# A change to a kernel

A Trainium2 kernel in raw Bass. Each change is traced through the code before it is run; then its result is given, and at the end why.

## The inputs

From the reference program:

~~~python
kernel_name = 'mk_gnn_ffn_d1_gnn_r8_17f448'
~~~

The reference program's inputs, by name, type and shape:

~~~text
x: float32 [6250, 256]
src: int32 [206250]
dst: int32 [206250]
edge_attr_64: float32 [206250, 64]
L0_gnn_Wq: float32 [256, 256]
L0_gnn_bq: float32 [256]
L0_gnn_Wk: float32 [256, 256]
L0_gnn_bk: float32 [256]
L0_gnn_Wv: float32 [256, 256]
L0_gnn_bv: float32 [256]
L0_gnn_We: float32 [256, 64]
L0_gnn_Wskip: float32 [256, 256]
L0_gnn_bskip: float32 [256]
L0_gnn_Wbeta: float32 [1, 768]
L0_gnn_ln1_g: float32 [256]
L0_gnn_ln1_b: float32 [256]
L0_gnn_ln2_g: float32 [256]
L0_gnn_ln2_b: float32 [256]
L0_gnn_W1: float32 [1024, 256]
L0_gnn_b1: float32 [1024]
L0_gnn_W2: float32 [256, 1024]
L0_gnn_b2: float32 [256]
L0_ffn_sW1: float32 [256, 256]
L0_ffn_sb1: float32 [256]
L0_ffn_sW2: float32 [256, 128]
L0_ffn_sb2: float32 [128]
L0_ffn_sW3: float32 [128, 256]
L0_ffn_sb3: float32 [256]
L0_ffn_eW1: float32 [4, 256, 128]
L0_ffn_eb1: float32 [4, 128]
L0_ffn_eW2: float32 [4, 128, 64]
L0_ffn_eb2: float32 [4, 64]
L0_ffn_eW3: float32 [4, 64, 256]
L0_ffn_eb3: float32 [4, 256]
L0_ffn_gW: float32 [256, 4]
L0_ffn_gb: float32 [4]
~~~

## The kernel

This version passes the check below. Parts that the changes do not touch are left out, as marked.

~~~python
from contextlib import ExitStack
import numpy as np
import concourse.bass as bass
from concourse import mybir
F32 = mybir.dt.float32
I32 = mybir.dt.int32
U32 = mybir.dt.uint32
ALU = mybir.AluOpType
ACT = mybir.ActivationFunctionType
AX = mybir.AxisListType
P = 128
BIG = 1.0e30
# ... lines 13 to 22 left out
def build(nc, a, out):
    N = out.shape[0]
    D = a["x"].shape[1]
    NP = a["x"].shape[0]
    NB = NP // P
    H = 8
    C = D // H
    DE = a["edge_attr"].shape[1]
    GN = P // H
    GB = P // GN
    NG = NB * GB
    T = a["tiles"]
    CH = T * P
    E = a["edges"]
    NCH = a["dst"].shape[0] // P
    KD = D // P
    CW = C + 1
    SCALE = 1.0 / float(np.sqrt(C))
    SLOTS = 4
    W7 = 7 if NB % 7 == 0 else 1
    N7 = NB // W7
    HID = a["W1T"].shape[1]
    KH = HID // P
    NE = a["gW"].shape[1]
    EH2 = a["eW2"].shape[2]
    ON = GN // 2
    NO = 2 * NG
    OW = CH // 2
    TO = T // 2
    HP = P // 2
    SW = OW + HP
    KB = SW // P
    HR = P // C
    assert T == 5 and KB * P == SW and DE == HP
    KV = 2 * D
    FP = KV + DE
    BLK = DE
    ZW = P + DE
    K3 = DE + GN
    BC = -(-(NO + 1) // P)
# ... lines 63 to 68 stand in the diff
    xn_v = xn_d.rearrange("(b p) d -> p b d", p=P)
    kv_v = kv_d.rearrange("(b p) d -> p b d", p=P)
    q_v = q_d.rearrange("k p n -> p k n")
    dst_rows = a["dst"].rearrange("(r c) -> r c", c=P)
    top = ExitStack()
    def sem(name):
        return top.enter_context(nc.semaphore(name))
# ... lines 76 to 82 left out
    with top:
        def sbt(stack, name, shape, dt=F32):
            return stack.enter_context(nc.sbuf_tensor(name, shape, dt))
        def pst(stack, name, shape, dt=F32):
            return stack.enter_context(nc.psum_tensor(name, shape, dt))
        ident = sbt(top, "ident", [P, P])
        U = sbt(top, "U", [P, NB, H * CW])
        passes = sbt(top, "passes", [1, 1], I32)
        offs = sbt(top, "offs", [1, NO + 2 * GB], I32)
        consts_ready = sem("consts_ready")
        mid = ExitStack()
        with mid:
            seln = sbt(mid, "seln", [P, GN])
# ... lines 96 to 101 left out
            with ExitStack() as s1:
# ... lines 103 to 114 left out
                Wkv = sbt(s1, "Wkv", [P, KD, KV])
                bkv = sbt(s1, "bkv", [P, KV])
                bq = sbt(s1, "bq", [P, KD])
                bqs = sbt(s1, "bqs", [P, KD])
                firsts = sbt(s1, "firsts", [P, NCH], I32)
# ... lines 120 to 123 left out
                rowi = sbt(s1, "rowi", [P, BC], I32)
                drow = sbt(s1, "drow", [P, BC, P], I32)
                cnt2 = sbt(s1, "cnt2", [P, BC])
                starti = sbt(s1, "starti", [P, BC], I32)
                srow = sbt(s1, "srow", [1, BC * P], I32)
# ... lines 129 to 133 left out
                pkv = [pst(s1, f"pkv{i}", [P, KV]) for i in range(3)]
# ... lines 135 to 141 left out
                xn_stored = [sem(f"xn_stored{i}") for i in range(2)]
                q_stored = [sem(f"q_stored{i}") for i in range(2)]
                kv_stored = [sem(f"kv_stored{i}") for i in range(2)]
# ... lines 145 to 151 stand in the diff
                with nc.Block() as block:
                    @block.sync
                    def _(sp):
                        sp.dma_start(firsts[:, :], a["dst_first"].partition_broadcast(P)).then_inc(first_landed, 16)
                        for i in range(N7):
                            sp.dma_start(U[:, i * W7:(i + 1) * W7, 0:D], x_d[:, i * W7:(i + 1) * W7, :]).then_inc(x_landed[i], 16)
                        sp.dma_start(bk_d.rearrange("(d o) -> d o", o=1), a["W3"][:, DE:DE + 1]).then_inc(bk_stored, 16)
# ... lines 159 to 161 left out
                        wv = a["WvT"].rearrange("(k p) c -> p k c", p=P)
                        for at, v0, v1 in ((2, 0, 1), (5, 1, 2), (6, 2, 4)):
# ... lines 164 to 169 stand in the diff
                                         ).then_inc(bias_landed, 16)
                        sp.wait_ge(wep_cleared, 1)
                        for c in range(KD):
                            sp.dma_start(WeP[c * DE:(c + 1) * DE, :, c * C:(c + 1) * C],
                                         a["WeT"][:, c * P:(c + 1) * P].rearrange("p (h c) -> p h c", h=HR)).then_inc(wep_landed, 16)
# ... lines 175 to 193 left out
                        for i in range(2):
                            n = len(range(i, N7, 2))
                            if n:
                                sp.wait_ge(xn_stored[i], 16 * n)
# ... lines 198 to 203 stand in the diff
                        pool.iota(rowi[:, :], pattern=[[ON * P, BC]], base=0, channel_multiplier=ON).then_inc(bval_ready, 1)
                        pool.wait_ge(consts_ready, 1)
                        pool.affine_select(out=ident[:, :], in_=ident[:, :], compare_op=ALU.not_equal, fill=1.0,
                                           base=0, pattern=[[-1, P]], channel_multiplier=1).then_inc(consts_ready, 1)
                        pool.memset(WeP[:, :, :], 0.0).then_inc(wep_cleared, 1)
                        pool.wait_ge(rowi_ready, 1)
                        for c in range(BC):
                            pool.indirect_dma_start(
                                out=drow[:, c, :], out_offset=None, in_=dst_rows,
                                in_offset=bass.IndirectOffsetOnAxis(ap=rowi[:, c:c + 1], axis=0),
# ... lines 214 to 222 left out
                        for c in range(KD):
                            for o in range(2):
                                for n in range(ON):
                                    chp.step(pool.affine_select(
                                        out=selh[:, c * HR:(c + 1) * HR], in_=selh[:, c * HR:(c + 1) * HR],
                                        compare_op=ALU.not_equal, fill=1.0, base=-(c * HP + o * C + n),
# ... lines 229 to 238 left out
                        for i in range(2):
                            chp.step(pool.memset(G3[i][:, :, :, :], 0.0))
                            for o in range(2):
                                for h in range(HR):
                                    g3 = G3[i][:, :, :, :].rearrange("p c (g o) r -> p (c g) o r", o=2)[:, :, o, h * ON:(h + 1) * ON]
                                    chp.step(pool.affine_select(out=g3, in_=g3, compare_op=ALU.not_equal, fill=-BIG, base=-(DE + o * ON),
                                                                pattern=[[0, KD * HP // GN], [-1, ON]], channel_multiplier=1))
                        pool.sem_inc(sel_ready, 1)
# ... lines 247 to 252 left out
                    def _(dve):
# ... lines 254 to 273 left out
                        dve.sem_inc(rowi_ready, 1)
                        dve.wait_ge(tiles_seen, NB)
                        mean_and_var(dve, ch, stats, mean, var, D)
                        dve.sem_inc(stats_done, 1)
# ... lines 278 to 316 left out
                    def _(act):
                        ch = Chain(act, "act1")
                        act.wait_ge(wv_landed, 48)
                        for f in range(KD):
                            act.wait_ge(tp_filled, f + 1)
                            act.activation(Wkv[:, f, 0:6 * BLK].rearrange("p (o c) -> p o c", c=3 * BLK)[:, :, 0:P],
                                           tp[f % 2][:, 0:KD * P].rearrange("p (o c) -> p o c", c=P), ACT.Copy).then_inc(tp_emptied, 1)
# ... lines 324 to 328 left out
                        def transposed(i, j):
                            n = WKT + i * W7 + j
                            act.wait_ge(tp_filled, n + 1)
                            act.activation(xT[i % 2][:, :, j * P:(j + 1) * P], tp[n % 2][:, 0:KD * P].rearrange(
                                "p (k n) -> p k n", n=P), ACT.Copy).then_inc(tp_emptied, 1)
# ... lines 334 to 348 left out
                    def _(pe):
# ... lines 350 to 355 left out
                        def transpose_rows(i, j):
# ... lines 357 to 359 left out
                            for c in range(KD):
                                t = pe.transpose(tp[n % 2][:, c * P:(c + 1) * P], xs[i % 2][:, j, c * P:(c + 1) * P], ident[:, :])
# ... lines 362 to 385 left out
                                if i + 1 < N7:
                                    transpose_rows(i + 1, j)
# ... lines 388 to 394 stand in the diff
                Pw = sbt(s2, "Pw", [P, SW])
                PT = sbt(s2, "PT", [P, KB, P])
                Zs = sbt(s2, "Zs", [P, ZW])
                outT = sbt(s2, "outT", [P, KD, 2, HP])
                zeaT = sbt(s2, "zeaT", [P, HR, 2, HP])
                nM = sbt(s2, "nM", [P, NB, GB])
                nMo = sbt(s2, "nMo", [P, GB])
                nMn = sbt(s2, "nMn", [P, GB])
                nmx = sbt(s2, "nmx", [P, GB])
                dM = sbt(s2, "dM", [P, GB])
                corr = sbt(s2, "corr", [P, GB])
                lsum = sbt(s2, "lsum", [P, GB])
                cdiag = sbt(s2, "cdiag", [P, GB, GN])
                ldiag = sbt(s2, "ldiag", [P, GB, GN])
                We = sbt(s2, "We", [P, KD, DE])
                Utmp = sbt(s2, "Utmp", [P, H, CW])
                ring = [pst(s2, f"ring{i}", [P, 4 * P]) for i in range(2)]
                pS = pst(s2, "pS", [P, 4 * P])
                pPT = pst(s2, "pPT", [P, 4 * P])
                pZ = pst(s2, "pZ", [P, 4 * P])
                pZv = pst(s2, "pZv", [P, 4 * P])
                pZe = pst(s2, "pZe", [P, 4 * P])
                pM = pst(s2, "pM", [P, 4 * P])
                HB = GB // 2
                PAIRS = [(t, min(t + 2, T)) for t in range(0, T, 2)]
                RB = len(PAIRS) * GB
                RING0 = 2 * len(PAIRS)
                assert RB % 2 == 0 and GB == 2 * SLOTS and len(PAIRS) == KB
                we_landed = sem("we_landed")
                qb_landed = [sem(f"qb_landed{i}") for i in range(2)]
# ... lines 425 to 434 stand in the diff
                g3_filled, g3_emptied = sem("g3_filled"), sem("g3_emptied")
                s_done, max_done, p_done = sem("s_done"), sem("max_done"), sem("p_done")
                pt_filled, pt_emptied = sem("pt_filled"), sem("pt_emptied")
                z_out, zt_filled, copied = sem("z_out"), sem("zt_filled"), sem("copied")
                dM_done, corr_done, cdiag_done, proj_done, merged = (
                    sem("dM_done"), sem("corr_done"), sem("cdiag_done"), sem("proj_done"), sem("merged"))
                blank = sem("blank")
                def long_loop(eng):
                    longest = eng.value_load(passes[0:1, 0:1], min_val=1, max_val=E)
                    return longest, eng.Fori(0, longest, OW)
                def blocks_done(eng, longest):
                    return eng.snap(((longest + (OW - 1)) // OW) * NB)
# ... lines 447 to 473 stand in the diff
                            _, at = nc.values_load_multi_w_load_instructions(
                                offs[0:1, bass.ds(first, n)], engines=[mybir.EngineType.SP], min_val=0, max_val=E,
                                skip_runtime_bounds_check_because="clamped to E by the vector engine")
                            return at
                        at = starts(0, 6)
                        for j in range(2):
                            load_indices(at[2 * j], at[2 * j + 1], j)
                        for i in range(2):
                            load_q(i, i * HP)
                        sp.dma_start(We[:, :, :], a["W3"].rearrange("(k p) f -> p k f", p=P)[:, :, 0:DE]).then_inc(we_landed, 16)
                        for j in range(2):
                            load_edges(at[2 * j], at[2 * j + 1], j)
                        load_indices(at[4], at[5], 2)
                        longest, loop = long_loop(sp)
                        with loop as e0:
                            ps = e0 // OW
                            sp.wait_ge(pass_ready, ps + 1)
                            sp.sem_inc(load_turns, 1)
                            with sp.Fori(0, NB) as b:
                                it = sp.snap(ps * NB + b)
                                for j in range(GB):
                                    if j % HB == 0:
                                        at = starts(b * (2 * GB) + 2 * (j + 2), 2 * (HB + 1))
                                        sp.wait_ge(qh_ready[j // HB], it * KD + KD)
                                        sp.sem_inc(load_turns, 1)
                                        load_q(j // HB, (b + 1) * P + (j // HB) * HP)
                                    k = 2 * (j % HB)
                                    sp.wait_ge(slot_free, it * GB + (j + 3))
                                    sp.sem_inc(load_turns, 1)
                                    load_edges(at[k], at[k + 1], j + 2)
                                    load_indices(at[k + 2], at[k + 3], j + 3)
# ... lines 505 to 524 stand in the diff
                            ps = e0 // OW
                            with pool.Fori(0, NB) as b:
                                it = pool.snap(ps * NB + b)
# ... lines 528 to 535 stand in the diff
                    def _(dve):
                        ch = Chain(dve, "dve2")
                        dve.sem_inc(slot_free, SLOTS)
                        for o in range(2):
                            for c in range(KD):
                                r = c * HP + o * C
                                dve.memset(pS[r:r + C, (1 - o) * OW:(1 - o) * OW + HP], -BIG).then_inc(blank, 1)
                        dve.memset(pZv[:, :], 0.0).then_inc(blank, 1)
                        dve.memset(pZe[0:DE, :], 0.0).then_inc(blank, 1)
# ... lines 545 to 547 left out
                        ch.step(dve.memset(ldiag[:, :, :], 0.0))
                        dve.sem_inc(cdiag_done, 1)
                        ch.step(dve.memset(nM[:, :, :], FLOOR))
# ... lines 551 to 556 stand in the diff
                                              ALU.not_equal).then_inc(neq_done, 1)
                        def maximum(j, value):
                            dve.wait_ge(s_done, value)
                            ch.step(dve.tensor_reduce(nmx[:, j:j + 1], pS[:, 0:SW], AX.X, ALU.max, negate=True))
                            dve.tensor_tensor(nMn[:, j:j + 1], nmx[:, j:j + 1], nMo[:, j:j + 1], ALU.min).then_inc(max_done, 1)
                        def pt_out(value):
                            dve.wait_ge(pt_filled, value)
                            dve.tensor_copy(PT[:, :, :], pPT[:, 0:SW].rearrange("p (t r) -> p t r", r=P)).then_inc(pt_emptied, 1)
                        def spread(half, value):
                            dve.wait_ge(qb_landed[half], value)
                            for c in range(KD):
                                dve.tensor_tensor(
                                    qh[half][:, c, :, :].rearrange("p x (h n) -> p x h n", n=ON),
                                    qb[half][:, c, :].rearrange("p (x n) -> p x n", n=ON)[:, :, None, :].to_broadcast([P, HP // ON, HR, ON]),
                                    hmask[:, None, :, None].to_broadcast([P, HP // ON, HR, ON]), ALU.mult).then_inc(qh_ready[half], 1)
                        def halves_out(half, value):
                            dve.wait_ge(zt_filled, value)
# ... lines 574 to 577 left out
                            for c in range(KD):
                                m = dve.tensor_copy(zeaT[c * DE:(c + 1) * DE, :, half, :].rearrange("p h (x n) -> p x h n", n=ON),
                                                    pZe[0:DE, :].rearrange("p (c x h n) -> p c x h n", c=KD, h=HR, n=ON)[:, c, :, :, :])
                            m.then_inc(copied, 1)
                        def merge(block, value):
                            dve.wait_ge(proj_done, value)
                            Ub = U[:, block, :].rearrange("p a (h c) -> p (a h) c", c=CW)
                            ch.step(dve.tensor_tensor(Utmp[:, :, :], Ub,
                                                      pM[:, H * CW:H * CW + H][:, :, None].to_broadcast([P, H, CW]), ALU.mult))
                            ch.step(dve.tensor_tensor(Ub, Utmp[:, :, :],
                                                      pM[:, 0:H * CW].rearrange("p (h c) -> p h c", c=CW), ALU.add))
                            dve.sem_inc(merged, 1)
                        def diagonal(dst, col):
                            return dve.tensor_tensor(dst[:, :, :], col[:, :, None].to_broadcast([P, GB, GN]),
# ... lines 592 to 597 stand in the diff
                        maximum(0, 1)
                        pt_out(1)
                        base = ch.n
                        BATCH = GB + 5
                        longest, loop = long_loop(dve)
                        with loop as e0:
                            ps = e0 // OW
                            pbase = ps * (NB * BATCH + 2)
                            with dve.Fori(0, NB) as b:
                                it = dve.snap(ps * NB + b)
                                nb = dve.snap((b + 1) % NB)
# ... lines 609 to 616 stand in the diff
                                        ch.step(diagonal(ldiag, lsum))
                                        dve.wait_ge(max_done, it * GB + GB)
                                        dve.tensor_sub(dM[:, :], nMn[:, :], nMo[:, :]).then_inc(dM_done, 1)
                                        ch.step(dve.tensor_copy(nM[:, bass.ds(b, 1), :].rearrange("p a g -> p (a g)"), nMn[:, :]))
# ... lines 621 to 626 stand in the diff
                                        halves_out(0, it * GB + (HB + 1))
# ... lines 628 to 633 stand in the diff
                            ch.base, ch.n = pbase + NB * BATCH + base, 0
                            ch.step(dve.tensor_scalar(offs[:, 0:NO], offs[:, 0:NO], float(OW), float(E), ALU.add, ALU.min))
                            ch.step(dve.tensor_scalar(offs[:, NO:NO + 2 * GB], offs[:, 0:2 * GB], float(OW), float(E), ALU.add, ALU.min))
                            dve.sem_inc(pass_ready, 1)
# ... lines 638 to 640 left out
                        merge(slice(NB - 1, NB), it + 1)
                    @block.scalar
                    def _(act):
                        def ft_out(j, q, n, value):
                            t0, t1 = PAIRS[q]
                            w = (t1 - t0) * P
                            act.wait_ge(ring_filled, value)
                            act.activation(FT[j % 2][:, :, t0 * P:t1 * P], ring[n % 2][:, 0:KD * w].rearrange("p (k e) -> p k e", e=w),
                                           ACT.Copy).then_inc(ring_emptied, 1)
                        def weights(j, value):
# ... lines 651 to 656 stand in the diff
                                           ).then_inc(g3_emptied, 1)
                        act.sem_inc(z_out, 1)
                        g3_out(0, 1)
                        n = 0
                        for j in range(2):
                            for q in range(len(PAIRS)):
# ... lines 663 to 668 stand in the diff
                            with act.Fori(0, NB) as b:
# ... lines 670 to 675 stand in the diff
                                        if q == 0:
# ... lines 677 to 686 stand in the diff
                    @block.tensor
                    def _(pe):
                        def g3(half):
                            for c in range(KD):
                                m = pe.matmul(pM[0:DE, c * HR * HP:(c + 1) * HR * HP], We[:, c, :],
                                              qh[half][:, c, :, :].rearrange("p x r -> p (x r)"), start=True, stop=True)
                            m.then_inc(g3_filled, 1)
                        def ft(j, q, n):
                            t0, t1 = PAIRS[q]
                            w = (t1 - t0) * P
                            for t in range(t0, t1):
                                for k in range(KD):
                                    m = pe.transpose(ring[n % 2][:, k * w + (t - t0) * P:k * w + (t - t0 + 1) * P],
                                                     F[j][:, t, k * 3 * BLK:k * 3 * BLK + P], ident[:, :])
                            m.then_inc(ring_filled, 1)
                        def scores(j, s):
                            half, g = j // HB, (j % HB) * 2
                            for x in range(2):
                                for c in range(KD):
                                    for o in range(2):
                                        r = c * HP + o * C
                                        rows, cols = slice(r, r + C), slice(o * HP, o * HP + OW)
                                        if x == 0:
                                            m = pe.matmul(pS[rows, cols], qh[half][:, c, g + o, :],
                                                          FT[j % 2][:, c, o * OW:(o + 1) * OW], start=True, stop=False)
                                        else:
                                            m = pe.matmul(pS[rows, cols], G3[half][0:K3, c, g + o, :],
                                                          F3[s][0:K3, o * OW:(o + 1) * OW], start=False, stop=True)
                            m.then_inc(s_done, 1)
                        def pt():
                            for t in range(KB):
                                m = pe.transpose(pPT[:, t * P:(t + 1) * P], Pw[:, t * P:(t + 1) * P], ident[:, :])
                            m.then_inc(pt_filled, 1)
                        def z_part(s, t):
                            for c in range(KD):
                                for o in range(2):
                                    rows = slice(c * HP + o * C, c * HP + (o + 1) * C)
                                    blocks = F[s][:, o * TO + t, :].rearrange("p (x d) -> p x d", d=BLK)
                                    f = blocks[:, 2:9:3, :] if c == 0 else blocks[:, 6:9, :]
# ... lines 726 to 731 stand in the diff
                            pe.transpose(pZe[0:DE, :].rearrange("p (c r) -> p c r", c=KD)[:, :, g], Zs[:, P:ZW], ident[:, :]).then_inc(zt_filled, 1)
                        def project():
                            byhead = pM[:, 0:H * CW].rearrange("p (h c) -> p h c", c=CW)
                            pairs = pM[:, 0:H * CW].rearrange("p (k h c) -> p k h c", k=KD, c=CW)
                            for c in range(KD):
                                pe.matmul(byhead[:, c * HR:(c + 1) * HR, 0:C], outT[:, c, :, :].rearrange("p a n -> p (a n)"),
                                          ident[:, :].rearrange("p (h c) -> p h c", c=C), start=(c == 0), stop=False)
                            for h in range(HR):
                                pe.matmul(pairs[:, :, h, 0:C], zeaT[:, h, :, :].rearrange("p a n -> p (a n)"), WeP[:, h, :].rearrange("p (k c) -> p k c", k=KD),
                                          start=False, stop=False)
                            pe.matmul(byhead[:, :, C], ldiag[:, :, :].rearrange("p g n -> p (g n)"), selh[:, :], start=False, stop=False)
                            pe.matmul(pM[:, H * CW:H * CW + H], cdiag[:, :, :].rearrange("p g n -> p (g n)"), selh[:, :],
                                      start=False, stop=True).then_inc(proj_done, 1)
                        pe.sem_inc(zt_filled, 1)
                        pe.wait_ge(we_landed, 16)
                        pe.wait_ge(qh_ready[0], KD)
                        g3(0)
                        n = 0
                        for j in range(2):
                            pe.wait_ge(gathered[j], 16 * T)
# ... lines 752 to 756 left out
                        pe.wait_ge(ring_emptied, n)
                        pe.wait_ge(neq_done, 1)
# ... lines 759 to 764 stand in the diff
                        with loop as e0:
                            ps = e0 // OW
                            with pe.Fori(0, NB) as b:
                                it = pe.snap(ps * NB + b)
                                rb = pe.snap(it * RB + RING0)
                                for j in range(GB):
                                    m = j * len(PAIRS)
                                    s, s2 = j % SLOTS, (j + 2) % SLOTS
                                    if j % HB == HB - 1:
                                        pe.wait_ge(g3_emptied, it * 2 + (2 if j < HB else 3))
                                    pe.wait_ge(ring_emptied, rb + m)
# ... lines 776 to 783 stand in the diff
                                        if t == KB - 1:
                                            z.then_inc(slot_free, 1)
                                        if t == 0:
# ... lines 787 to 813 stand in the diff
            W = W7
            xnb = sbt(s3, "xnb", [P, W, D])
            xb = sbt(s3, "xb", [P, W, D])
            ob = sbt(s3, "ob", [P, W, D])
# ... lines 818 to 885 left out
            with nc.Block() as block:
                @block.sync
                def _(sp):
# ... lines 889 to 915 left out
                    for dst, src in loads[:NW3S]:
                        sp.dma_start(dst, src).then_inc(ws_landed, 16)
                    sp.dma_start(xnb[:, :, :], xn_v[:, 0:W, :]).then_inc(xn_landed, 16)
                    for dst, src in loads[NW3S:]:
                        sp.dma_start(dst, src).then_inc(w3_landed, 16)
                    sp.dma_start(xb[:, :, :], x_d[:, 0:W, :]).then_inc(xb_landed, 16)
                    if N7 > 1:
                        with sp.Fori(1, N7) as i:
                            sp.wait_ge(xn_used, i)
                            sp.dma_start(xnb[:, :, :], xn_v[:, bass.ds(i * W, W), :]).then_inc(xn_landed, 16)
                            sp.wait_ge(x_used, i)
                            sp.dma_start(xb[:, :, :], x_d[:, bass.ds(i * W, W), :]).then_inc(xb_landed, 16)
                @block.gpsimd
                def _(pool):
# ... lines 930 to 933 left out
                    pool.sem_inc(out_free, 1)
                    if N7 > 1:
                        with pool.Fori(0, N7 - 1) as i:
                            pool.wait_ge(out_ready, i + 1)
                            pool.sem_inc(store_turns, 1)
# ... lines 939 to 941 left out
                            pool.sem_inc(out_free, 1)
# ... lines 943 to 953 left out
                def _(dve):
                    ch = Chain(dve, "dve3")
                    dve.sem_inc(nat_emptied, 1)
# ... lines 957 to 963 left out
                    with dve.Fori(0, N7) as i:
# ... lines 965 to 969 left out
                        def layernorm(dst, src, t0, t1):
# ... lines 971 to 974 left out
                            dve.sem_inc(var_ready, 1)
# ... lines 976 to 981 left out
                        def after_attention(p, t0, t1):
# ... lines 983 to 995 left out
                            if p == NPT - 1:
                                dve.sem_inc(xn_used, 1)
# ... lines 998 to 1002 left out
                        def after_ffn(p, t0, t1):
# ... lines 1004 to 1014 left out
                            if p == NPT - 1:
                                dve.sem_inc(x_used, 1)
# ... lines 1017 to 1082 left out
                        dve.sem_inc(out_ready, 1)
                        assert ch.n == DVE3 * NPT + DVE3_STEP, ch.n
                @block.scalar
                def _(act):
                    act.sem_inc(tr_emptied, 1)
                    act.sem_inc(hid_emptied, 1)
                    act.wait_ge(rows_set, 2)
                    with act.Fori(0, N7) as i:
                        hid_i = act.snap(i * HIDN)
                        hn = [0]
                        def transposed(r, p):
                            for j in range(*parts[p]):
                                act.wait_ge(tr_filled, i * (3 * W) + (r * W + j + 1))
                                act.activation(rT[:, :, j * P:(j + 1) * P], tr[j % 2][:, 0:KD * P].rearrange(
                                    "p (k n) -> p k n", n=P), ACT.Copy).then_inc(tr_emptied, 1)
# ... lines 1098 to 1113 left out
                        def hidden(dst, func, bias, w, rws=P):
# ... lines 1115 to 1117 left out
                            act.activation(dst, hid[n % 2][0:rws, 0:w], func, bias=bias).then_inc(hid_emptied, 1)
# ... lines 1119 to 1161 left out
                def _(pe):
                    pe.wait_ge(ws_landed, 16 * NW3S)
                    pe.wait_ge(rows_set, 2)
                    with pe.Fori(0, N7) as i:
# ... lines 1166 to 1205 left out
                        for p, (t0, t1) in enumerate(parts):
# ... lines 1207 to 1225 left out
                            for j in range(t1 - t0):
                                cols = slice(j * P, (j + 1) * P)
# ... lines 1228 to 1233 left out
def kernel(**inputs):
# ... lines 1235 to 1237 left out
    N, D = g["x"].shape
    E, DE = g["edge_attr_64"].shape
    NP = -(-N // P) * P
    tiles = -(-int(E * 16 * 1.1) // (N * P))
    CH = tiles * P
    EP = -(-(E + CH) // P) * P
    x = np.zeros((NP, D), np.float32)
    x[:N] = g["x"]
    src = np.zeros(EP, np.int32)
    src[:E] = g["src"]
    dst = np.full(EP, 1 << 20, np.int32)
# ... lines 1249 to 1251 left out
    def T(w):
        return np.ascontiguousarray(np.swapaxes(w, -1, -2))
    def cols(v):
# ... lines 1255 to 1280 left out
~~~

## The check

Each version is built for the chip and then run in the instruction-level simulator with its race detector on. The run must end, and the outputs must be finite and agree with the reference within bounds. A version can fail by a data race, a semaphore race, a deadlock, NaN or inf, wrong values, a read of memory that it has not written, or a refusal by the build. The simulator fills memory that was never written with NaN and refuses most reads of bytes that still belong to an earlier tile. The race detector takes semaphore waits and drains, with what follows from them, as order. Queue order serves between TensorE's matmuls and transposes, except in the row-tile case below; on another engine it does not order a compute instruction's write after an earlier compute instruction's read, whatever the distance. It also counts as data races, when nothing orders them, two engines on one PSUM bank and 32-partition quadrant, reads included; two matmuls from different row tiles of one tiling mode into one bank and quadrant; and two Pool instructions in which different Q7 cores both read or both write the same 16 partitions, the cores being counted from each operand's start partition. A wait on an engine's compute instruction covers its earlier compute instructions. Most reads of SBUF or PSUM bytes last written under another tensor's name are refused, padding included.

## Change 1, to the kernel above

~~~diff
--- before.py
+++ after.py
@@ -63,6 +63,7 @@
     xn_d = nc.dram_tensor("xn_rows", [NP, D], F32, kind="Internal").ap()
     kv_d = nc.dram_tensor("kv_rows", [NP, KV], F32, kind="Internal").ap()
     q_d = nc.dram_tensor("q_cols", [KD, P, NP + P], F32, kind="Internal").ap()
+    src_d = nc.dram_tensor("src_front", [HP + a["src"].shape[0]], I32, kind="Internal").ap()
     bk_d = nc.dram_tensor("bk_row", [D], F32, kind="Internal").ap()
     bound_d = nc.dram_tensor("bounds", [BC * P], I32, kind="Internal").ap()
     x_d = a["x"].rearrange("(b p) d -> p b d", p=P)
@@ -145,7 +146,7 @@
                 tp_filled, tp_emptied, q_filled, q_emptied = sem("tp_f"), sem("tp_e"), sem("q_f"), sem("q_e")
                 kv_filled, kv_emptied = sem("kv_f"), sem("kv_e")
                 bval_ready, rowi_ready, start_ready = sem("bval_r"), sem("rowi_r"), sem("start_r")
-                wep_cleared, wep_landed = sem("wep_cleared"), sem("wep_landed")
+                wep_cleared, wep_landed, src_stored = sem("wep_cleared"), sem("wep_landed"), sem("src_stored")
                 q_steps = [(h0, min(4, W7 - h0)) for h0 in range(0, W7, 4)]
                 Q7 = len(q_steps) * KD
                 WKT = 2
@@ -164,6 +165,8 @@
                             sp.dma_start(Wkv[:, :, at * BLK:(at + v1 - v0) * BLK], wv[:, :, v0 * BLK:v1 * BLK]).then_inc(wv_landed, 16)
                             sp.dma_start(bkv[:, at * BLK:(at + v1 - v0) * BLK], a["bv"][v0 * BLK:v1 * BLK].partition_broadcast(P)
                                          ).then_inc(bias_landed, 16)
+                        sp.dma_start(src_d[HP:], a["src"]).then_inc(src_stored, 16)
+                        sp.dma_start(src_d[0:HP], a["src"][0:HP]).then_inc(src_stored, 16)
                         sp.wait_ge(bk_stored, 16)
                         for o in range(KD):
                             sp.dma_start(bkv[:, o * 3 * BLK:o * 3 * BLK + P], bk_d[o * P:(o + 1) * P].partition_broadcast(P)
@@ -198,6 +201,7 @@
                                 sp.wait_ge(q_stored[i], 16 * (n + (i == 0)))
                                 sp.wait_ge(kv_stored[i], 16 * n)
                         sp.wait_ge(wep_landed, 16 * KD)
+                        sp.wait_ge(src_stored, 32)
                     @block.gpsimd
                     def _(pool):
                         pool.memset(ident[:, :], 0.0).then_inc(consts_ready, 1)
@@ -388,7 +392,7 @@
             with ExitStack() as s2:
                 F = [sbt(s2, f"F{i}", [P, T, FP]) for i in range(SLOTS)]
                 F3 = [sbt(s2, f"F3{i}", [P, CH]) for i in range(SLOTS)]
-                srci = [sbt(s2, f"srci{i}", [P, T], I32) for i in range(GB)]
+                srci = [sbt(s2, f"srci{i}", [P, 2 * KB], I32) for i in range(GB)]
                 FT = [sbt(s2, f"FT{i}", [P, KD, CH]) for i in range(2)]
                 qb = [sbt(s2, f"qb{i}", [P, KD, HP]) for i in range(2)]
                 qh = [sbt(s2, f"qh{i}", [P, KD, HP // ON, C]) for i in range(2)]
@@ -425,10 +429,10 @@
                 qh_ready = [sem(f"qh_ready{i}") for i in range(2)]
                 idx_landed = [sem(f"idx_landed{i}") for i in range(GB)]
                 f3_landed = [sem(f"f3_landed{i}") for i in range(SLOTS)]
-                ea_landed = [sem(f"ea_landed{i}") for i in range(SLOTS)]
                 gathered = [sem(f"gathered{i}") for i in range(SLOTS)]
-                IDX, F3N, EAN = 64, 64, 64
-                slot_free = sem("slot_free")
+                IDX, F3N = 32, 64
+                slot_free, idx_ready = sem("slot_free"), sem("idx_ready")
+                ea_filled, ea_emptied, ea_turns = sem("ea_filled"), sem("ea_emptied"), sem("ea_turns")
                 load_turns, gather_turns = sem("load_turns"), sem("gather_turns")
                 neq_done, pass_ready = sem("neq_done"), sem("pass_ready")
                 ring_filled, ring_emptied = sem("ring_filled"), sem("ring_emptied")
@@ -447,27 +451,18 @@
                 with nc.Block() as block:
                     @block.sync
                     def _(sp):
-                        src_t, dst_t, ea_t = a["src"][TO * P:], a["dst"], a["edge_attr"][TO * P:, :]
-                        src_b, ea_b = a["src"][HP:], a["edge_attr"][HP:, :]
+                        src_t = src_d[HP:]
                         def load_indices(oa, ob, j):
                             s, done = srci[j % GB], idx_landed[j % GB]
-                            sp.dma_start(s[:, 0:TO], a["src"][bass.ds(oa, TO * P)].rearrange("(t p) -> p t", p=P)).then_inc(done, 16)
-                            sp.dma_start(s[0:HP, TO:TO + 1], src_t[bass.ds(oa, HP)].rearrange("(p t) -> p t", t=1)).then_inc(done, 16)
-                            sp.dma_start(s[HP:P, TO:TO + 1], a["src"][bass.ds(ob, HP)].rearrange("(p t) -> p t", t=1)).then_inc(done, 16)
-                            sp.dma_start(s[:, TO + 1:T], src_b[bass.ds(ob, TO * P)].rearrange("(t p) -> p t", p=P)).then_inc(done, 16)
+                            sp.dma_start(s[:, 0:KB], src_t[bass.ds(oa, KB * P)].rearrange("(t p) -> p t", p=P)).then_inc(done, 16)
+                            sp.dma_start(s[:, KB:2 * KB], src_d[bass.ds(ob, KB * P)].rearrange("(t p) -> p t", p=P)).then_inc(done, 16)
                         def load_edges(oa, ob, j):
                             s = j % SLOTS
                             for o, at in enumerate((oa, ob)):
                                 cols = slice(o * OW, (o + 1) * OW)
-                                sp.dma_start(F3[s][DE:K3, cols].bitcast(I32), dst_t[bass.ds(at, OW)].partition_broadcast(GN)
+                                sp.dma_start(F3[s][DE:K3, cols].bitcast(I32), a["dst"][bass.ds(at, OW)].partition_broadcast(GN)
                                              ).then_inc(f3_landed[s], 16)
                                 sp.dma_start(F3[s][0:DE, cols], a["edge_attrT"][:, bass.ds(at, OW)]).then_inc(f3_landed[s], 16)
-                            sp.dma_start(F[s][:, 0:TO, KV:FP], a["edge_attr"][bass.ds(oa, TO * P), :].rearrange("(t p) d -> p t d", p=P)
-                                         ).then_inc(ea_landed[s], 16)
-                            sp.dma_start(F[s][0:HP, TO, KV:FP], ea_t[bass.ds(oa, HP), :]).then_inc(ea_landed[s], 16)
-                            sp.dma_start(F[s][HP:P, TO, KV:FP], a["edge_attr"][bass.ds(ob, HP), :]).then_inc(ea_landed[s], 16)
-                            sp.dma_start(F[s][:, TO + 1:T, KV:FP], ea_b[bass.ds(ob, TO * P), :].rearrange("(t p) d -> p t d", p=P)
-                                         ).then_inc(ea_landed[s], 16)
                         def load_q(half, first):
                             sp.dma_start(qb[half][:, :, :], q_v[:, :, bass.ds(first, HP)]).then_inc(qb_landed[half], 16)
                         def starts(first, n):
@@ -505,20 +500,18 @@
                             done = sp.snap(ps * NB + NB)
                             sp.wait_ge(idx_landed[2], done * IDX + IDX)
                             sp.sem_inc(load_turns, 1)
-                            for s in range(2):
-                                sp.wait_ge(ea_landed[s], done * (2 * EAN) + EAN)
-                                sp.sem_inc(load_turns, 1)
                     @block.gpsimd
                     def _(pool):
                         def gather(j):
                             s = j % SLOTS
                             for t in range(T):
+                                col = t if t < KB else t + 1
                                 pool.indirect_dma_start(
                                     out=F[s][:, t, 0:KV], out_offset=None, in_=kv_d,
-                                    in_offset=bass.IndirectOffsetOnAxis(ap=srci[j % GB][:, t:t + 1], axis=0),
+                                    in_offset=bass.IndirectOffsetOnAxis(ap=srci[j % GB][:, col:col + 1], axis=0),
                                 ).then_inc(gathered[s], 16)
                         for j in range(2):
-                            pool.wait_ge(idx_landed[j], IDX)
+                            pool.wait_ge(idx_ready, j + 1)
                             gather(j)
                         longest, loop = long_loop(pool)
                         with loop as e0:
@@ -528,8 +521,7 @@
                                 for j in range(GB):
                                     pool.wait_ge(slot_free, it * GB + (j + 3))
                                     pool.sem_inc(gather_turns, 1)
-                                    first = 1 if j + 2 < GB else 2
-                                    pool.wait_ge(idx_landed[(j + 2) % GB], it * IDX + IDX * first)
+                                    pool.wait_ge(idx_ready, it * GB + (j + 3))
                                     pool.sem_inc(gather_turns, 1)
                                     gather(j + 2)
                     @block.vector
@@ -551,6 +543,11 @@
                         ch.step(dve.tensor_scalar(offs[:, NO:NO + 2 * GB], offs[:, 0:2 * GB], float(OW), float(E), ALU.add, ALU.min))
                         dve.sem_inc(pass_ready, 1)
                         dve.wait_ge(blank, 8)
+                        def join_indices(j, value):
+                            dve.wait_ge(idx_landed[j], value)
+                            dve.tensor_copy(srci[j][HP:P, KB - 1:KB], srci[j][HP:P, KB:KB + 1]).then_inc(idx_ready, 1)
+                        for j in range(2):
+                            join_indices(j, IDX)
                         def neq(j, c, value):
                             dve.wait_ge(f3_landed[j], value)
                             dve.tensor_scalar(F3[j][DE:K3, :], F3[j][DE:K3, :].bitcast(I32), nid[DE:K3, c], None,
@@ -592,6 +589,7 @@
                                                      seln[:, None, :].to_broadcast([P, GB, GN]), ALU.mult)
                         for i in range(2):
                             spread(i, 16)
+                        join_indices(2, IDX)
                         ch.step(dve.tensor_copy(nMo[:, :], nM[:, 0, :]))
                         for j in range(2):
                             neq(j, slice(j, j + 1), F3N)
@@ -609,8 +607,6 @@
                                 pb = dve.snap((b + (NB - 1)) % NB)
                                 ch.base, ch.n = dve.snap(pbase + b * BATCH + base), 0
                                 for j in range(GB):
-                                    if j == 1:
-                                        merge(bass.ds(pb, 1), it + 1)
                                     neq((j + 2) % SLOTS, bass.ds(b * GB + (j + 2), 1), it * (2 * F3N) + F3N * ((j + 2) // SLOTS + 1))
                                     if j == GB - 1:
                                         dve.wait_ge(p_done, it * GB + GB)
@@ -621,6 +617,8 @@
                                         dve.wait_ge(dM_done, it + 1)
                                         ch.step(dve.tensor_copy(nMo[:, :], nM[:, bass.ds(nb, 1), :].rearrange("p a g -> p (a g)")))
                                     maximum((j + 1) % GB, it * GB + (j + 2))
+                                    if j == 1:
+                                        merge(bass.ds(pb, 1), it + 1)
                                     if j == 0:
                                         halves_out(1, it * GB + 1)
                                     if j == HB:
@@ -628,6 +626,7 @@
                                     if j % HB == HB - 1:
                                         spread(j // HB, it * 16 + 32)
                                     pt_out(it * GB + (j + 2))
+                                    join_indices((j + 3) % GB, it * IDX + IDX * (1 if j + 3 < GB else 2))
                                 dve.wait_ge(corr_done, it + 1)
                                 diagonal(cdiag, corr).then_inc(cdiag_done, 1)
                                 assert ch.n == BATCH, ch.n
@@ -651,6 +650,10 @@
                             act.wait_ge(max_done, value)
                             act.activation(Pw[:, :], pS[:, 0:SW], ACT.Exp, bias=nMn[:, j:j + 1],
                                            accum_out=lsum[:, j:j + 1]).then_inc(p_done, 1)
+                        def ea_out(s, value):
+                            act.wait_ge(ea_filled, value)
+                            act.activation(F[s][:, :, KV:FP], pM[:, 0:T * DE].rearrange("p (t d) -> p t d", d=DE), ACT.Copy
+                                           ).then_inc(ea_emptied, 1)
                         def g3_out(half, value):
                             act.wait_ge(g3_filled, value)
                             act.activation(G3[half][0:DE, :, :, :].rearrange("p c x r -> p (c x r)"), pM[0:DE, :], ACT.Copy
@@ -663,6 +666,7 @@
                                 ft_out(j, q, n, n + 1)
                                 n += 1
                         weights(0, 1)
+                        ea_out(0, 1)
                         longest, loop = long_loop(act)
                         with loop as e0:
                             ps = e0 // OW
@@ -670,6 +674,10 @@
                                 it = act.snap(ps * NB + b)
                                 rb = act.snap(it * RB + RING0)
                                 for j in range(GB):
+                                    if j == 2:
+                                        g3_out(1, it * 2 + 2)
+                                    if j == 5:
+                                        g3_out(0, it * 2 + 3)
                                     for q in range(len(PAIRS)):
                                         m = j * len(PAIRS) + q
                                         ft_out(j, q, RING0 + m, rb + (m + 1))
@@ -677,10 +685,7 @@
                                             weights((j + 1) % GB, it * GB + (j + 2))
                                     act.wait_ge(slot_free, it * GB + (SLOTS + j + 1))
                                     act.activation(Zs[:, :], pZ[:, 0:ZW], ACT.Copy).then_inc(z_out, 1)
-                                    if j == 2:
-                                        g3_out(1, it * 2 + 2)
-                                    if j == 5:
-                                        g3_out(0, it * 2 + 3)
+                                    ea_out((j + 1) % SLOTS, it * GB + (j + 2))
                                     if j == GB - 1:
                                         act.wait_ge(dM_done, it + 1)
                                         act.activation(corr[:, :], dM[:, :], ACT.Exp).then_inc(corr_done, 1)
@@ -726,6 +731,10 @@
                                     m = pe.matmul(pZ[rows, 0:ZW].rearrange("p (x d) -> p x d", d=BLK), PT[:, t, rows], f,
                                                   start=(t == 0), stop=(t == KB - 1))
                             return m
+                        def ea_rows(s):
+                            for t in range(T):
+                                m = pe.transpose(pM[:, t * DE:(t + 1) * DE], F3[s][0:DE, t * P:(t + 1) * P], ident[0:DE, 0:DE])
+                            m.then_inc(ea_filled, 1)
                         def zt(j):
                             g = slice((j % HB) * HP, (j % HB + 1) * HP)
                             pe.transpose(pZv[:, :].rearrange("p (c r) -> p c r", c=KD)[:, :, g], Zs[:, 0:P], ident[:, :])
@@ -759,6 +768,7 @@
                         pe.wait_ge(g3_emptied, 1)
                         pe.wait_ge(blank, 8)
                         scores(0, 0)
+                        ea_rows(0)
                         pe.wait_ge(p_done, 1)
                         pt()
                         longest, loop = long_loop(pe)
@@ -776,8 +786,17 @@
                                     pe.wait_ge(neq_done, it * GB + (j + 2))
                                     pe.wait_ge(p_done, it * GB + (j + 1))
                                     scores((j + 1) % GB, (j + 1) % SLOTS)
+                                    pe.wait_ge(ea_emptied, it * GB + (j + 1))
+                                    if j == 1:
+                                        pe.wait_ge(cdiag_done, it + 1)
+                                        project()
+                                    if j == 2:
+                                        pe.wait_ge(qh_ready[1], it * KD + KD)
+                                        g3(1)
+                                    if j == 5:
+                                        pe.wait_ge(qh_ready[0], it * KD + 2 * KD)
+                                        g3(0)
                                     pe.wait_ge(pt_emptied, it * GB + (j + 1))
-                                    pe.wait_ge(ea_landed[s], it * (2 * EAN) + EAN * (j // SLOTS + 1))
                                     pe.wait_ge(z_out, it * GB + (j + 1))
                                     for t in range(KB):
                                         z = z_part(s, t)
@@ -787,27 +806,24 @@
                                             pe.wait_ge(gathered[s2], it * (16 * T * 2) + 16 * T * ((j + 2) // SLOTS + 1))
                                         pe.wait_ge(ring_emptied, rb + (m + t - 1))
                                         ft(s2, t, RING0 + m + t)
+                                    if j == 1:
+                                        pe.wait_ge(merged, it + 1)
                                     if j == 2:
-                                        pe.wait_ge(merged, it + 1)
-                                        pe.wait_ge(qh_ready[1], it * KD + KD)
-                                        g3(1)
+                                        pe.wait_ge(g3_emptied, it * 2 + 2)
                                     if j == 5:
-                                        pe.wait_ge(g3_emptied, it * 2 + 2)
-                                        pe.wait_ge(qh_ready[0], it * KD + 2 * KD)
-                                        g3(0)
+                                        pe.wait_ge(g3_emptied, it * 2 + 3)
+                                    if j in (1, 2, 5):
+                                        pe.sem_inc(ea_turns, 1)
+                                    ea_rows((j + 1) % SLOTS)
                                     pe.wait_ge(p_done, it * GB + (j + 2))
                                     pt()
                                     if j % HB == 0:
                                         pe.wait_ge(copied, it * 2 + (1 if j < HB else 2))
                                     pe.wait_ge(z_out, it * GB + (j + 2))
                                     zt(j)
-                                    if j == 0:
-                                        pe.wait_ge(g3_emptied, it * 2 + 1)
-                                        pe.wait_ge(cdiag_done, it + 1)
-                                        project()
                         it = blocks_done(pe, longest)
                         pe.wait_ge(copied, it * 2 + 1)
-                        pe.wait_ge(g3_emptied, it * 2 + 1)
+                        pe.wait_ge(ea_emptied, it * GB + 1)
                         pe.wait_ge(cdiag_done, it + 1)
                         project()
         with ExitStack() as s3:
~~~

### Trace

1. Hunks in order.
 - New DRAM `src_d`, `HP` longer than `src`, is filled by two SP DMAs on `src_stored`, waited at 32.
 - `srci` grows from 5 to 6 columns; `IDX` drops to 32 with two loads per tile.
 - `ea_landed` and its DMAs into `F[s][..., KV:FP]` go. `ea_filled`, `ea_emptied`, `ea_turns` and `idx_ready` come.
 - Pool gathers take column `t` or `t + 1` and wait `idx_ready`.
 - DVE gains `join_indices`; `merge` moves after `maximum` at j=1.
 - ACT gains `ea_out`; `g3_out` moves to the head of steps 2 and 5.
 - PE gains `ea_rows` into `pM`; `project` moves from j=0 to j=1, `g3` moves earlier, and the final wait changes.

2. Sizes: the slices give KD=2, D=256, C=32, GN=16, GB=8, OW=320, SW=384, KB=3, TO=2, DE=64, KV=512, FP=576. `srci` grows by 4 bytes in each of 8 buffers, 32 bytes in all. Semaphores: four `ea_landed` leave, four names arrive, plus `src_stored`.

3. Do the indices match? `s[:, 0:KB]` holds src[oa+128t+p]. `s[:, KB:2*KB]` holds src_d[ob+128t+p] = src[ob-64+128t+p]. Column 3, rows 64..127, is src[ob..ob+63]; the join copies it over column 2, rows 64..127. Columns 4 and 5 are src[ob+64+p] and src[ob+192+p]. The old tiles 2, 3 and 4 were the same. Column 3, rows 0..63, is never gathered. At ob=E the read ends at E+384 inside HP+EP, since EP is at least E+640. The front 64 entries are written from `a["src"][0:HP]`, so at ob=0 nothing is unwritten. The first block ends on `sp.wait_ge(src_stored, 32)`, the full count of both DMAs, which the Trainium skill's DMA page says means that the data landed.

4. Is the join legal? Input and output both start at partition 64. The copy is int32 on VectorE; even if converted through fp32, node indices would be exact below 2^24, far above a row count here.

5. Index counts. Initial joins 0, 1, 2 give `idx_ready`=3. DVE step j brings it to it*8+j+4. Pool at step j gathers tile j+2 and waits it*8+j+3: at it=0, j=0 that is 3, meaning tile 2 joined. At j=7 it is 10, tile 9, joined at step 6. `idx_landed`: steps 0..4 join slots 3..7 at it*32+32, their first load of the block; steps 5..7 join slots 0..2 at it*32+64. Both match 32 per load.

6. Can SP overwrite `srci` too early? At step j it loads tile j+3 over tile j-5, after `slot_free` at it*8+j+3, that is z of tile j-2. That z followed the PE wait on `gathered`, which followed pool's `idx_ready` wait and the join. Join, gather and earlier semaphore wait are all ordered before the load.

7. Edge rows. F3 columns 0..319 come from oa, 320..639 from ob. Transposing columns 128t..128t+127 puts ob's first 64 on rows 64..127 of tile 2, as the old DMAs did. Output is fp32 [128,64], input [64,128], identity [64,64]; five write `pM` columns 0..319, within one 2 KiB bank. Every row tile starts at 0.
 - Who wrote F3 rows 0..63? The `edge_attrT` DMA; DVE waits `f3_landed` in `neq`, and PE waits `neq_done` for tile j+1 before `scores`, ahead of `ea_rows`. Tile 0 has `neq_done` 1.
 - Reload of F3 for tile j+2 waits z of tile j-2, whose `ea_rows` was earlier on PE.

8. `ea_emptied` values. `ea_rows(0)` and `ea_out(0, 1)` count 1. PE step j waits it*8+j+1, then reads tile j in `z_part`; `ea_rows` makes it*8+j+2, and ACT waits the same. At j=7 the count is it*8+9, matching the next block's j=0 wait of (it+1)*8+1. ACT writes F slot (j+1)%4 after waiting it*8+j+5 on `slot_free`, z of tile j, hence tile j-3 is read already.

9. Sharing of `pM`. Start: `g3_emptied` 1 precedes `ea_rows(0)`. At j=1: `ea_emptied` it*8+2, `project`, then `merged` it+1 before `ea_rows`. At j=2: `ea_emptied` it*8+3, `g3(1)`, then `g3_emptied` it*2+2. At j=5: `g3(0)`, then it*2+3. Every engine change on the bank has a wait. After transposes leave bits, does `project` accumulate on them? Its first matmul has start=True over all four quadrants; the skill's PSUM page says this clears the whole bank's bits, so the later ones overwrite first.

10. Does moving `project` change its operands? PE waited `copied` it*2+1 at j=0, so half 1 is out; `halves_out(0)` is at DVE step 4, after `merge` waited `proj_done`. `cdiag_done` it+1 follows the ldiag and cdiag writes. New ldiag and cdiag come at step 7 and after, past the merge. Operands hold.

11. Cycle at j=1? DVE `maximum(2, it*8+3)` needs `scores(2)`, which PE issues before `project`. DVE merges; PE then gets `merged`, runs `ea_rows`, then pt, which `pt_out` awaits. With the old merge position nothing else needed it earlier. ACT meanwhile finishes ft and weights without `ea_filled`. No cycle.

12. Cycle at j=2 or 5? ACT sits at `g3_out(1)` first. PE needs ring_emptied rb+6, p_done it*8+3 and ea_emptied it*8+3, all from ACT step 1, and qh_ready[1] it*2+2, from the previous spread. At 5, qh_ready[0] it*2+4 comes from DVE step 3, with load_q from SP step 0. G3[0] was last read by `scores(3)` and G3[1] by tile 7, both before the refill. Steps 3 and 7 keep their `g3_emptied` waits.

13. DVE's join at step j needs SP's load after z of tile j-2, already passed. `BATCH`: 8 maxima, 2 merges, 3 others, 13 = GB+5.

14. Ends. PE's final `ea_emptied` it*8+1 is the last `ea_out`, so `project` finds `pM` free. Each last-step index load is met by a join, and slot 2 also by SP's `done * IDX + IDX`. The removed SP waits guarded DMAs that no longer exist; offs is still rewritten after DVE's `f3_landed` waits on loads that followed the register reads.

15. Weighing: no fault was found. The riskiest new access is `ea_rows` into `pM` beside `g3`, `project` and `merge`; it is closed by the `merged`, `g3_emptied` and `ea_emptied` waits. A small doubt stays over how the builder splits the long one-dimensional copy into `src_d`. The forecast is a pass.

Verdict before the run: it passes the check (chance of passing: 84 in 100).

### Result

The version passed the check. It also gave the right result on a Trainium2 chip.

## Why change 1 passed

A near version failed with a data race:

~~~text
PsumBankConflict: PSUM bank conflict (core 0): Activation READ(pZ) and the earlier PE WRITE(pZ) both use PSUM bank 4, partitions 0-31, and nothing orders them: the earlier instruction is PE instruction #329 and engine Activation is only synchronized with PE instructions through #324.
Prior Instruction I-2688 :  PE Matmult out=[dt.float32@pZ_set+448:[[512, 128], [1, 64]]] in=[dt.float32@ident_set:[[128, 64], [1, 64]], dt.float32@F31_set+512:[[640, 64], [1, 128]]] start_tensor_calc=True stop_tensor_calc=True is_transpose=True tile_size=(64, 128) tile_position=(0, 0)  update:S[ea_filled]++1
[cut]
~~~

From that version to this one (the hunks that bear on the fault; 6 others are left out):

~~~diff
--- before.py
+++ after.py
@@ -653,5 +653,5 @@
                         def ea_out(s, value):
                             act.wait_ge(ea_filled, value)
-                            act.activation(F[s][:, :, KV:FP], pZ[:, ZW:ZW + T * DE].rearrange("p (t d) -> p t d", d=DE), ACT.Copy
+                            act.activation(F[s][:, :, KV:FP], pM[:, 0:T * DE].rearrange("p (t d) -> p t d", d=DE), ACT.Copy
                                            ).then_inc(ea_emptied, 1)
                         def g3_out(half, value):
@@ -734,5 +734,5 @@
                         def ea_rows(s):
                             for t in range(T):
-                                m = pe.transpose(pZ[:, ZW + t * DE:ZW + (t + 1) * DE], F3[s][0:DE, t * P:(t + 1) * P], ident[0:DE, 0:DE])
+                                m = pe.transpose(pM[:, t * DE:(t + 1) * DE], F3[s][0:DE, t * P:(t + 1) * P], ident[0:DE, 0:DE])
                             m.then_inc(ea_filled, 1)
                         def zt(j):
@@ -787,6 +787,15 @@
                                     pe.wait_ge(p_done, it * GB + (j + 1))
                                     scores((j + 1) % GB, (j + 1) % SLOTS)
+                                    pe.wait_ge(ea_emptied, it * GB + (j + 1))
+                                    if j == 1:
+                                        pe.wait_ge(cdiag_done, it + 1)
+                                        project()
+                                    if j == 2:
+                                        pe.wait_ge(qh_ready[1], it * KD + KD)
+                                        g3(1)
+                                    if j == 5:
+                                        pe.wait_ge(qh_ready[0], it * KD + 2 * KD)
+                                        g3(0)
                                     pe.wait_ge(pt_emptied, it * GB + (j + 1))
-                                    pe.wait_ge(ea_emptied, it * GB + (j + 1))
                                     pe.wait_ge(z_out, it * GB + (j + 1))
                                     for t in range(KB):
@@ -798,13 +807,13 @@
                                         pe.wait_ge(ring_emptied, rb + (m + t - 1))
                                         ft(s2, t, RING0 + m + t)
+                                    if j == 1:
+                                        pe.wait_ge(merged, it + 1)
+                                    if j == 2:
+                                        pe.wait_ge(g3_emptied, it * 2 + 2)
+                                    if j == 5:
+                                        pe.wait_ge(g3_emptied, it * 2 + 3)
+                                    if j in (1, 2, 5):
+                                        pe.sem_inc(ea_turns, 1)
                                     ea_rows((j + 1) % SLOTS)
-                                    if j == 2:
-                                        pe.wait_ge(merged, it + 1)
-                                        pe.wait_ge(qh_ready[1], it * KD + KD)
-                                        g3(1)
-                                    if j == 5:
-                                        pe.wait_ge(g3_emptied, it * 2 + 2)
-                                        pe.wait_ge(qh_ready[0], it * KD + 2 * KD)
-                                        g3(0)
                                     pe.wait_ge(p_done, it * GB + (j + 2))
                                     pt()
~~~

The weak place is where `ea_rows` puts its transposes. PE issues them after the z matmuls, while ACT reads z with `act.activation(Zs[:, :], pZ[:, 0:ZW], ACT.Copy)` after waits on `ring_filled`, `max_done` and `slot_free`, none of which covers the `ea_rows` of the same step.

The near version wrote `pZ[:, ZW + t * DE:ZW + (t + 1) * DE]`: columns 192 to 511, disjoint from ACT's 0 to 191 but in the same bank. Its message names offset 448, which is 192 + 4*64, and `F31_set+512`: t=4 of slot 1. Five transposes end at #329, and ACT is synchronized only through #324, likely the last `ft` transpose. The checker's rule is one bank and quadrant, reads included; the Trainium skill's PSUM page gives the same rule for the chip.

This version writes `pM[:, t * DE:(t + 1) * DE]`, so that read shares no bank with `ea_rows`. `pM` also serves `project` and `g3`. `pe.wait_ge(ea_emptied, it * GB + (j + 1))` precedes both, and `merged`, `g3_emptied` at `it * 2 + 2` and at `it * 2 + 3` precede `ea_rows` at j = 1, 2 and 5.

The trace in hindsight. The forecast was right. Step 9 decided it: it follows `pM` through `ea_rows`, `project` and `g3`, with a wait at each change of engine, and step 8's counts (it*8+j+1 before, it*8+j+2 after) hold on recount. Steps 11 and 12 close the cycles that the shared bank could have made. The trace never compared `ea_rows` with ACT's read of `pZ`, which only the near version needed. The pass settles step 15's doubt over the copy into `src_d`.

To carry over. When new TensorE output is placed in a PSUM bank already in use, check every other engine's access to that bank, disjoint columns included, for a wait that covers the new instructions and not just the earlier matmuls.
